# Ordering of the second LayerNorm's high/low split between the Scalar and Vector engines in a hand-synchronised attention + MoE kernel

A Trainium2 kernel in raw Bass, reviewed for correctness before it was run.

## The reference

~~~python
import numpy as np
import jax
import jax.numpy as jnp
def _softmax(x, axis=-1):
    return jax.nn.softmax(x, axis=axis)
def _gelu(x):
    return jax.nn.gelu(x, approximate=True)
def _silu(x):
    return jax.nn.silu(x)
def _sigmoid(x):
    return jax.nn.sigmoid(x)
def _layernorm(x, axis=-1, eps=1e-05):
    m = jnp.mean(x, axis=axis, keepdims=True)
    v = jnp.var(x, axis=axis, keepdims=True)
    return (x - m) / jnp.sqrt(v + eps)
def _scatter_add(tgt, idx, src, axis=0):
    return tgt.at[idx].add(src)
def _segment_sum(src, seg, n):
    return jax.ops.segment_sum(src, seg, n)
kernel_name = 'mk_seq_preln_d1_jaxref_r8_290538'
def setup_inputs(seed: int=0):
    np.random.seed(seed)
    _w = jnp.asarray
    def _L0_attn_setup():
        import jax, jax.numpy as jnp
        import numpy as np
        NUM_HEADS = 16
        EPS = 1e-06
        def _split_heads(t, h):
            b, s, d = t.shape
            return t.reshape(b, s, h, d // h).transpose(0, 2, 1, 3)
        key = jax.random.key(seed)
        ks = jax.random.split(key, 6)
        b, s, d = (4, 512, 128)
        scale = 1.0 / np.sqrt(d)
        return {'x': jax.random.normal(ks[0], (b, s, d), dtype=jnp.float32), 'wq': jax.random.normal(ks[1], (d, d), dtype=jnp.float32) * scale, 'wk': jax.random.normal(ks[2], (d, d), dtype=jnp.float32) * scale, 'wv': jax.random.normal(ks[3], (d, d), dtype=jnp.float32) * scale, 'wo': jax.random.normal(ks[4], (d, d), dtype=jnp.float32) * scale, 'bo': jnp.zeros((d,), dtype=jnp.float32)}
    _L0_attn_in = _L0_attn_setup()
    def _L0_ffn_setup():
        import jax, jax.numpy as jnp
        import numpy as np
        S, B, H, F, E, K = (256, 2, 128, 256, 8, 2)
        def _moe_forward(hidden_states, router_w, w1, b1, w2, b2):
            s, b, h = hidden_states.shape
            T = s * b
            x = hidden_states.reshape(T, h)
            logits = jnp.einsum('th,eh->te', x, router_w)
            topk_logits, topk_idx = jax.lax.top_k(logits, K)
            probs = jax.nn.softmax(topk_logits, axis=-1)
            combine = jnp.zeros((T, E), dtype=x.dtype)
            combine = combine.at[jnp.arange(T)[:, None], topk_idx].add(probs.astype(x.dtype))
            hmid = jnp.einsum('th,efh->etf', x, w1) + b1[:, None, :]
            hmid = jax.nn.gelu(hmid, approximate=False)
            y = jnp.einsum('etf,ehf->eth', hmid, w2) + b2[:, None, :]
            out = jnp.einsum('eth,te->th', y, combine)
            return out.reshape(s, b, h)
        key = jax.random.key(seed)
        ks = jax.random.split(key, 6)
        std = 0.02
        return {'hidden_states': jax.random.normal(ks[0], (S, B, H), dtype=jnp.float32), 'router_w': jax.random.normal(ks[1], (E, H), dtype=jnp.float32) * std, 'w1': jax.random.normal(ks[2], (E, F, H), dtype=jnp.float32) * (1.0 / np.sqrt(H)), 'b1': jnp.zeros((E, F), dtype=jnp.float32), 'w2': jax.random.normal(ks[3], (E, H, F), dtype=jnp.float32) * (1.0 / np.sqrt(F)), 'b2': jnp.zeros((E, H), dtype=jnp.float32)}
    _L0_ffn_in = _L0_ffn_setup()
    _d = {'L0_attn_x': _L0_attn_in['x'], 'L0_attn_wq': _L0_attn_in['wq'], 'L0_attn_wk': _L0_attn_in['wk'], 'L0_attn_wv': _L0_attn_in['wv'], 'L0_attn_wo': _L0_attn_in['wo'], 'L0_attn_bo': _L0_attn_in['bo'], 'L0_ffn_router_w': _L0_ffn_in['router_w'], 'L0_ffn_w1': _L0_ffn_in['w1'], 'L0_ffn_b1': _L0_ffn_in['b1'], 'L0_ffn_w2': _L0_ffn_in['w2'], 'L0_ffn_b2': _L0_ffn_in['b2']}
    _x0 = _d['L0_attn_x']
    _d['L0_attn_x'] = jax.random.normal(jax.random.fold_in(jax.random.key(seed), 1), (4, 1024, 128), dtype=_x0.dtype)
    del _x0
    return _d
def reference(L0_attn_x, L0_attn_wq, L0_attn_wk, L0_attn_wv, L0_attn_wo, L0_attn_bo, L0_ffn_router_w, L0_ffn_w1, L0_ffn_b1, L0_ffn_w2, L0_ffn_b2):
    def _L0_attn_ref(x, wq, wk, wv, wo, bo):
        import jax, jax.numpy as jnp
        import numpy as np
        NUM_HEADS = 16
        EPS = 1e-06
        def _split_heads(t, h):
            b, s, d = t.shape
            return t.reshape(b, s, h, d // h).transpose(0, 2, 1, 3)
        h = NUM_HEADS
        q = _split_heads(x @ wq.T, h)
        k = _split_heads(x @ wk.T, h)
        v = _split_heads(x @ wv.T, h)
        qf = jax.nn.elu(q) + 1.0
        kf = jax.nn.elu(k) + 1.0
        k_sum = jnp.sum(kf, axis=-2)
        denom = jnp.sum(qf * k_sum[:, :, None, :], axis=-1, keepdims=True) + EPS
        kv = jnp.einsum('bhsd,bhse->bhde', kf, v)
        q_kv = jnp.einsum('bhsd,bhde->bhse', qf, kv)
        out = q_kv / denom
        b, _, s, dh = out.shape
        out = out.transpose(0, 2, 1, 3).reshape(b, s, h * dh)
        return out @ wo.T + bo
    def _L0_ffn_ref(hidden_states, router_w, w1, b1, w2, b2):
        import jax, jax.numpy as jnp
        import numpy as np
        S, B, H, F, E, K = (256, 2, 128, 256, 8, 2)
        def _moe_forward(hidden_states, router_w, w1, b1, w2, b2):
            s, b, h = hidden_states.shape
            T = s * b
            x = hidden_states.reshape(T, h)
            logits = jnp.einsum('th,eh->te', x, router_w)
            topk_logits, topk_idx = jax.lax.top_k(logits, K)
            probs = jax.nn.softmax(topk_logits, axis=-1)
            combine = jnp.zeros((T, E), dtype=x.dtype)
            combine = combine.at[jnp.arange(T)[:, None], topk_idx].add(probs.astype(x.dtype))
            hmid = jnp.einsum('th,efh->etf', x, w1) + b1[:, None, :]
            hmid = jax.nn.gelu(hmid, approximate=False)
            y = jnp.einsum('etf,ehf->eth', hmid, w2) + b2[:, None, :]
            out = jnp.einsum('eth,te->th', y, combine)
            return out.reshape(s, b, h)
        return _moe_forward(hidden_states, router_w, w1, b1, w2, b2)
    x = L0_attn_x
    x = x + _L0_attn_ref(_layernorm(x, axis=-1), L0_attn_wq, L0_attn_wk, L0_attn_wv, L0_attn_wo, L0_attn_bo)
    x = x + _L0_ffn_ref(_layernorm(x, axis=-1), L0_ffn_router_w, L0_ffn_w1, L0_ffn_b1, L0_ffn_w2, L0_ffn_b2)
    return x
_drawn_inputs = setup_inputs
def setup_inputs(seed=0):
    import zlib
    import numpy as np
    out = dict(_drawn_inputs(seed))
    spreads = {'L0_attn_bo': (0.0, 0.1), 'L0_ffn_b1': (0.0, 0.1), 'L0_ffn_b2': (0.0, 0.1)}
    factors = {}
    for name, (base, spread) in spreads.items():
        noise = np.random.default_rng([zlib.crc32(name.encode()), seed]).standard_normal(out[name].shape)
        drawn = base * np.exp(spread * noise) if base else spread * noise
        out[name] = jnp.asarray(drawn.astype(out[name].dtype))
    for name, factor in factors.items():
        out[name] = (out[name] * factor).astype(out[name].dtype)
    return out
~~~

## The kernel before

This version failed with a data race:

~~~text
PsumBankConflict: PSUM bank conflict (core 0): DVE READ(work0) and the earlier Activation READ(work0) both use PSUM bank 0, partitions 0-31, and nothing orders them: the earlier instruction is Activation instruction #13 and engine DVE is only synchronized with Activation instructions through #12. Two engines may not access one 2048-byte PSUM bank within the same 32-partition quadrant at the same time, reads included and whether or not their bytes overlap (here partitions 0-127 on Activation and 0-127 on DVE): the bank is one single-ported RAM per partition and the hardware does not arbitrate. On trn2 the NEFF runs to completion and NRT reports TRAINIUM_NC_ERROR_TYPE_PSUM_COLLISION (NRT_EXEC_COMPLETED_WITH_ERR, code 1004), a colliding read can return corrupted data and a colliding Activation or DVE write is mostly dropped; measured for every pairing of a PE write, an Activation read or write and a DVE read or write in one block, clean across quadrants and across banks. Order the two with a semaphore wait, or put them on different banks. (neuron-cc's scheduler fences such pairs, in a pass concourse does not run; Tile serializes the accesses to each PSUM bank.)
Prior Instruction I-607 : ACT Activation out=[dt.float32@xn2T_set:[[1024, 128], [1, 512]]] in=[dt.float32@work0_set:[[512, 128], [1, 512]], 0, 1, 0] func=ActivationFunctionType.Copy  update:S[xn2T_done]++1
[cut]
~~~

~~~python
from contextlib import ExitStack
import concourse.bass as bass
from concourse import mybir
P = 128
F32 = mybir.dt.float32
F32R = mybir.dt.float32r
ALU = mybir.AluOpType
ACT = mybir.ActivationFunctionType
AX_X = mybir.AxisListType.X
ds = bass.ds
LN_EPS = 1e-5
DEN_EPS = 1e-6
BELOW_ALL = -3.0e38
def attention_moe_program(nc, x, wqT, wkvT, woT, bo, routerT, w1T, b1T, w2T, b2T, out):
    B, S, D = x.shape
    E = routerT.shape[1]
    F = w1T.shape[1] // E
    FC = F // P
    TPB = S // P
    HALF = TPB // 2
    NH = 16
    DH = D // NH
    HW = HALF * P
    assert D == P and HW == 512 and TPB * E <= P
    with ExitStack() as ctx:
        def sb(name, shape, dt=F32):
            return ctx.enter_context(nc.sbuf_tensor(name, shape, dt))
        def ps(name, shape):
            return ctx.enter_context(nc.psum_tensor(name, shape, F32))
        def sem(name):
            return ctx.enter_context(nc.semaphore(name))
        wq_sb = sb("wq_sb", [P, D])
        wkv_sb = sb("wkv_sb", [P, 2, D])
        wo_sb = sb("wo_sb", [P, D])
        bo_sb = sb("bo_sb", [P, D])
        router_sb = sb("router_sb", [P, E])
        w1_sb = sb("w1_sb", [P, E * F])
        w1_hi = sb("w1_hi", [P, E * F], F32R)
        w1_lo = sb("w1_lo", [P, E * F], F32R)
        b1_sb = sb("b1_sb", [P, E * FC])
        w2_sb = sb("w2_sb", [P, E * FC, D])
        b2_sb = sb("b2_sb", [P, E])
        ident = sb("ident", [P, P])
        head_mask = sb("head_mask", [P, P])
        head_cols = sb("head_cols", [P, NH])
        rank = sb("rank", [P, TPB, E])
        minus_half = sb("minus_half", [P, TPB])
        x_sb = sb("x_sb", [P, B * TPB * D])
        ln1_parts = sb("ln1_parts", [P, TPB, 6])
        ln1_mv = sb("ln1_mv", [P, TPB, 2])
        ln1_ve = sb("ln1_ve", [P, TPB])
        ln1_rstd = sb("ln1_rstd", [P, TPB])
        xn1 = sb("xn1", [P, TPB, D])
        xn1T = sb("xn1T", [P, 2, HW])
        exp_q = sb("exp_q", [P, 2, HW])
        qfT = sb("qfT", [P, 2, HW])
        exp_k = sb("exp_k", [P, 2, HW])
        kf = sb("kf", [P, TPB, D])
        v_ones = sb("v_ones", [P, TPB, D + 4])
        kv_heads = sb("kv_heads", [P, D])
        ksum_heads = sb("ksum_heads", [P, NH])
        den = sb("den", [P, TPB * NH])
        rden = sb("rden", [P, TPB, NH])
        att = sb("att", [P, TPB, D])
        attT = sb("attT", [P, 2, HW])
        ln2_parts = sb("ln2_parts", [P, TPB, 6])
        ln2_mv = sb("ln2_mv", [P, TPB, 2])
        ln2_ve = sb("ln2_ve", [P, TPB])
        ln2_rstd = sb("ln2_rstd", [P, TPB])
        xn2 = sb("xn2", [P, TPB, D])
        xn2T = sb("xn2T", [P, TPB * P])
        xn2_hi = sb("xn2_hi", [P, B * TPB * P], F32R)
        xn2_lo = sb("xn2_lo", [P, B * TPB * P], F32R)
        logits = sb("logits", [P, TPB, E])
        rt_a = sb("rt_a", [P, TPB, E])
        rt_b = sb("rt_b", [P, TPB, E])
        first = sb("first", [P, TPB, E])
        second = sb("second", [P, TPB, E])
        top1 = sb("top1", [P, TPB])
        top2 = sb("top2", [P, TPB])
        best = sb("best", [P, TPB])
        gap = sb("gap", [P, TPB])
        tanh_gap = sb("tanh_gap", [P, TPB])
        prob1 = sb("prob1", [P, TPB])
        prob2 = sb("prob2", [P, TPB])
        combine = sb("combine", [P, TPB, E])
        combineT = sb("combineT", [TPB * E, P])
        combine_all = sb("combine_all", [P, 2, E, HW])
        hidden = sb("hidden", [P, 2, FC, HW])
        scaled = sb("scaled", [P, 2, HW])
        acc = sb("acc", [P, 2, HW])
        combine_dram = nc.dram_tensor("combine_dram", [B * TPB * E, P], F32, kind="Internal").ap()
        work = [ps("work0", [P, 512]), ps("work1", [P, 512])]
        kv_ps = ps("kv_ps", [P, 512])
        h_ps = [[ps(f"h_ps{s}{c}", [P, 512]) for c in range(FC)] for s in range(2)]
        y_ps = ps("y_ps", [P, 512])
        den_ps = kv_ps[:, 256:256 + TPB * NH]
        logit_ps = kv_ps[:, 384:384 + TPB * E]
        combT_ps = kv_ps[0:TPB * E, 0:P]
        NAMES = """w_attn w_moe x_in consts zeros
            split passed
            ln1_parts_done ln1_mv_done ln1_ve_done ln1_rstd_done xn1_done xn1T_ps xn1T_done bo_added
            q_ps exp_q_done exp_q_min qf_done k_ps exp_k_done exp_k_min kf_done v_ps v_done
            kv_sum kv_done num_ps den_done rden_done att_done attT_ps attT_done x1_ps x1_done
            ln2_parts_done ln2_mv_done ln2_ve_done ln2_rstd_done xn2_done xn2T_ps xn2_hi_done xn2T_done xn2_lo_done
            logit_done route gap_done tanh_done combine_done combT_done combT_copied comb_stored comb_in
            h_done gelu_done y_done scaled_done acc_done outT_done out_done out_stored""".split()
        s = {n: sem(n) for n in NAMES}
        def wait_apart(eng, name, value):
            eng.wait_ge(s[name], value)
            eng.sem_inc(s["passed"], 1)
        def token_cols(b, j, n):
            return ds((b * TPB + j) * P, n * P)
        x_dram = x.rearrange("b (p j) d -> b p (j d)", j=TPB)
        out_dram = out.rearrange("b (p j) d -> b p (j d)", j=TPB)
        def load_x(sp, b):
            if isinstance(b, int):
                src = x_dram[b]
            else:
                src = x_dram[ds(b, 1)].rearrange("o p n -> (o p) n")
            sp.dma_start(x_sb[:, token_cols(b, 0, TPB)], src).then_inc(s["x_in"], 16)
        def spread_combine(sp, b, half):
            src = combine_dram[ds(b * (TPB * E) + half * HALF * E, HALF * E), :]
            src = src.rearrange("(j e) p -> e j p", e=E)
            for e in range(E):
                sp.dma_start(combine_all[:, half, e, :].rearrange("q (j p) -> q j p", p=P),
                             src[e:e + 1].broadcast_to([P, HALF, P])).then_inc(s["comb_in"], 16)
        def store_out(sp, b, half):
            sp.wait_ge(s["out_done"], b * 2 + half + 1)
            if isinstance(b, int):
                dst = out_dram[b][:, half * HALF * D:(half + 1) * HALF * D]
            else:
                dst = out_dram[ds(b, 1)].rearrange("o p n -> (o p) n")[:, half * HALF * D:(half + 1) * HALF * D]
            sp.dma_start(dst, x_sb[:, token_cols(b, half * HALF, HALF)]).then_inc(s["out_stored"], 16)
        def store_combine(sp, b):
            sp.wait_ge(s["combT_copied"], b + 1)
            sp.dma_start(combine_dram[ds(b * (TPB * E), TPB * E), :], combineT[:, :]).then_inc(s["comb_stored"], 16)
            sp.wait_ge(s["comb_stored"], b * 16 + 16)
        def dve_ln_stats(dve, b, which):
            src_cols = x_sb
            parts, mv = (ln1_parts, ln1_mv) if which == 1 else (ln2_parts, ln2_mv)
            for j in range(TPB):
                last = nc.vector.bn_stats(parts[:, j, :], src_cols[:, token_cols(b, j, 1)])
            last.then_inc(s[f"ln{which}_parts_done"], 1)
            wait_apart(dve, f"ln{which}_parts_done", b + 1)
            for j in range(TPB):
                last = nc.vector.bn_aggr(mv[:, j, :], parts[:, j, :])
            last.then_inc(s[f"ln{which}_mv_done"], 1)
        def pool_rstd(pool, b, which):
            mv, ve, rstd = (ln1_mv, ln1_ve, ln1_rstd) if which == 1 else (ln2_mv, ln2_ve, ln2_rstd)
            wait_apart(pool, f"ln{which}_mv_done", b + 1)
            nc.gpsimd.tensor_scalar(ve[:, :], mv[:, :, 1], LN_EPS, None, ALU.add).then_inc(s[f"ln{which}_ve_done"], 1)
            pool.wait_ge(s[f"ln{which}_ve_done"], b + 1)
            nc.gpsimd.tensor_tensor(rstd[:, :], ve[:, :], minus_half[:, :], ALU.pow).then_inc(s[f"ln{which}_rstd_done"], 1)
        def dve_ln_apply(dve, b, which):
            mv, rstd, xn, done = (ln1_mv, ln1_rstd, xn1, "xn1_done") if which == 1 else (ln2_mv, ln2_rstd, xn2, "xn2_done")
            dve.wait_ge(s[f"ln{which}_rstd_done"], b + 1)
            for j in range(TPB):
                last = nc.vector.tensor_scalar(xn[:, j, :], x_sb[:, token_cols(b, j, 1)], mv[:, j, 0:1], rstd[:, j:j + 1],
                                               ALU.subtract, ALU.mult)
                if j % HALF == HALF - 1:
                    last.then_inc(s[done], 1)
        def pe_transpose_half(dst, src, half):
            for j in range(HALF):
                last = nc.tensor.transpose(dst[:, j * P:(j + 1) * P], src[:, half * HALF + j, :], ident[:, :])
            return last
        class Pe:
            def __init__(self, pe, b):
                self.pe, self.b = pe, b
            def norm1_transposed(self, h):
                pe, b = self.pe, self.b
                pe.wait_ge(s["xn1_done"], b * 2 + h + 1)
                if not isinstance(b, int) or b > 0:
                    pe.wait_ge(s["xn2_lo_done"], b * 2 - 1 + h)
                    pe.wait_ge(s["xn2T_done"], b * 2 - 1 + h)
                pe_transpose_half(work[h], xn1, h).then_inc(s["xn1T_ps"], 1)
            def queries(self, h):
                pe, b = self.pe, self.b
                pe.wait_ge(s["xn1T_done"], b * 2 + h + 1)
                nc.tensor.matmul(work[h][:, :], wq_sb[:, :], xn1T[:, h, :], start=True, stop=True).then_inc(s["q_ps"], 1)
            def keys(self, h):
                pe, b = self.pe, self.b
                pe.wait_ge(s["qf_done"], b * 2 + h + 1)
                for j in range(HALF):
                    last = nc.tensor.matmul(work[h][:, j * P:(j + 1) * P], xn1T[:, h, j * P:(j + 1) * P], wkv_sb[:, 0, :],
                                            start=True, stop=True)
                last.then_inc(s["k_ps"], 1)
            def values(self, h):
                pe, b = self.pe, self.b
                pe.wait_ge(s["kf_done"], b * 2 + h + 1)
                for j in range(HALF):
                    last = nc.tensor.matmul(work[h][:, j * P:(j + 1) * P], xn1T[:, h, j * P:(j + 1) * P], wkv_sb[:, 1, :],
                                            start=True, stop=True)
                last.then_inc(s["v_ps"], 1)
            def kv_sums(self):
                pe, b = self.pe, self.b
                pe.wait_ge(s["v_done"], b * 2 + 2)
                if not isinstance(b, int) or b > 0:
                    pe.wait_ge(s["combT_copied"], b)
                for j in range(TPB):
                    last = nc.tensor.matmul(kv_ps[:, 0:D + 1], kf[:, j, :], v_ones[:, j, 0:D + 1],
                                            start=(j == 0), stop=(j == TPB - 1))
                last.then_inc(s["kv_sum"], 1)
            def numerators(self, h):
                pe, b = self.pe, self.b
                pe.wait_ge(s["kv_done"], b + 1)
                for j in range(HALF):
                    t = h * HALF + j
                    q = qfT[:, h, j * P:(j + 1) * P]
                    nc.tensor.matmul(den_ps[:, t * NH:(t + 1) * NH], q, ksum_heads[:, :], start=True, stop=True)
                    last = nc.tensor.matmul(work[h][:, j * P:(j + 1) * P], q, kv_heads[:, :], start=True, stop=True)
                last.then_inc(s["num_ps"], 1)
            def att_transposed(self, h):
                pe, b = self.pe, self.b
                pe.wait_ge(s["att_done"], b * 2 + h + 1)
                pe_transpose_half(work[h], att, h).then_inc(s["attT_ps"], 1)
            def out_projection(self, h):
                pe, b = self.pe, self.b
                pe.wait_ge(s["attT_done"], b * 2 + h + 1)
                for j in range(HALF):
                    last = nc.tensor.matmul(work[h][:, j * P:(j + 1) * P], attT[:, h, j * P:(j + 1) * P], wo_sb[:, :],
                                            start=True, stop=True)
                last.then_inc(s["x1_ps"], 1)
            def norm2_transposed(self, h):
                pe, b = self.pe, self.b
                pe.wait_ge(s["xn2_done"], b * 2 + h + 1)
                pe_transpose_half(work[h], xn2, h).then_inc(s["xn2T_ps"], 1)
            def router(self):
                pe, b = self.pe, self.b
                pe.wait_ge(s["xn2T_done"], b * 2 + 2)
                for t in range(TPB):
                    last = nc.tensor.matmul(logit_ps[:, t * E:(t + 1) * E], xn2T[:, t * P:(t + 1) * P], router_sb[:, :],
                                            start=True, stop=True)
                last.then_inc(s["logit_done"], 1)
            def combine_transposed(self):
                pe, b = self.pe, self.b
                wait_apart(pe, "combine_done", b + 1)
                nc.tensor.transpose(combT_ps, combine[:, :, :].rearrange("p j e -> p (j e)"), ident[:, :])\
                    .then_inc(s["combT_done"], 1)
        class Act:
            def __init__(self, act, b):
                self.act, self.b = act, b
            def norm1_copy(self, h):
                self.act.wait_ge(s["xn1T_ps"], self.b * 2 + h + 1)
                nc.scalar.activation(xn1T[:, h, :], work[h][:, :], ACT.Copy).then_inc(s["xn1T_done"], 1)
            def exp_queries(self, h):
                self.act.wait_ge(s["q_ps"], self.b * 2 + h + 1)
                nc.scalar.activation(exp_q[:, h, :], work[h][:, :], ACT.Exp).then_inc(s["exp_q_done"], 1)
            def exp_keys(self, h):
                self.act.wait_ge(s["k_ps"], self.b * 2 + h + 1)
                nc.scalar.activation(exp_k[:, h, :], work[h][:, :], ACT.Exp).then_inc(s["exp_k_done"], 1)
            def values_copy(self, h):
                self.act.wait_ge(s["v_ps"], self.b * 2 + h + 1)
                nc.scalar.activation(v_ones[:, h * HALF:(h + 1) * HALF, 0:D],
                                     work[h][:, :].rearrange("p (j d) -> p j d", d=D), ACT.Copy).then_inc(s["v_done"], 1)
            def att_copy(self, h):
                self.act.wait_ge(s["attT_ps"], self.b * 2 + h + 1)
                nc.scalar.activation(attT[:, h, :], work[h][:, :], ACT.Copy).then_inc(s["attT_done"], 1)
            def norm2_copies(self, h):
                self.act.wait_ge(s["xn2T_ps"], self.b * 2 + h + 1)
                nc.scalar.activation(xn2_hi[:, token_cols(self.b, h * HALF, HALF)], work[h][:, :], ACT.Copy)\
                    .then_inc(s["xn2_hi_done"], 1)
                nc.scalar.activation(xn2T[:, h * HW:(h + 1) * HW], work[h][:, :], ACT.Copy).then_inc(s["xn2T_done"], 1)
            def tanh(self):
                self.act.wait_ge(s["gap_done"], self.b + 1)
                nc.scalar.activation(tanh_gap[:, :], gap[:, :], ACT.Tanh, scale=0.5).then_inc(s["tanh_done"], 1)
            def combine_copy(self):
                self.act.wait_ge(s["combT_done"], self.b + 1)
                if not isinstance(self.b, int) or self.b > 0:
                    self.act.wait_ge(s["comb_stored"], self.b * 16)
                nc.scalar.activation(combineT[:, :], combT_ps, ACT.Copy).then_inc(s["combT_copied"], 1)
        def pool_clamp(pool, b, which, h):
            buf = exp_q if which == "q" else exp_k
            wait_apart(pool, f"exp_{which}_done", b * 2 + h + 1)
            nc.gpsimd.tensor_scalar(buf[:, h, :], buf[:, h, :], 1.0, None, ALU.min).then_inc(s[f"exp_{which}_min"], 1)
        def pool_add_bo(pool, b):
            pool.wait_ge(s["xn1_done"], b * 2 + 2)
            for j in range(TPB):
                cols = x_sb[:, token_cols(b, j, 1)]
                last = nc.gpsimd.tensor_tensor(cols, cols, bo_sb[:, :], ALU.add)
            last.then_inc(s["bo_added"], 1)
        def dve_features(dve, b, which, h):
            buf, dst, done = (exp_q, qfT[:, h, :], "qf_done") if which == "q" else (exp_k, kf[:, h * HALF:(h + 1) * HALF, :], "kf_done")
            dve.wait_ge(s[f"exp_{which}_min"], b * 2 + h + 1)
            src, e = work[h][:, :], buf[:, h, :]
            if which == "k":
                dst = dst.rearrange("p j d -> p (j d)")
            nc.vector.scalar_tensor_tensor(dst, src, 0.0, e, ALU.max, ALU.add).then_inc(s[done], 1)
        def dve_kv(dve, b):
            dve.wait_ge(s["kv_sum"], b + 1)
            nc.vector.tensor_tensor(kv_heads[:, :], kv_ps[:, 0:D], head_mask[:, :], ALU.mult)
            nc.vector.tensor_scalar(ksum_heads[:, :], head_cols[:, :], kv_ps[:, D:D + 1], None, ALU.mult).then_inc(s["kv_done"], 1)
        def dve_den(dve, b):
            dve.wait_ge(s["num_ps"], b * 2 + 2)
            nc.vector.tensor_scalar(den[:, :], den_ps, DEN_EPS, None, ALU.add).then_inc(s["den_done"], 1)
            dve.wait_ge(s["den_done"], b + 1)
            nc.vector.reciprocal(rden[:, :, :].rearrange("p j n -> p (j n)"), den[:, :]).then_inc(s["rden_done"], 1)
            dve.wait_ge(s["rden_done"], b + 1)
        def dve_att(dve, b, h):
            r = rden[:, h * HALF:(h + 1) * HALF, :].rearrange("p j n -> p (j n)").unsqueeze(2).broadcast_to([P, HALF * NH, DH])
            nc.vector.tensor_tensor(att[:, h * HALF:(h + 1) * HALF, :].rearrange("p j (n e) -> p (j n) e", e=DH),
                                    work[h][:, :].rearrange("p (m e) -> p m e", e=DH), r, ALU.mult).then_inc(s["att_done"], 1)
        def dve_x1(dve, b, h):
            dve.wait_ge(s["x1_ps"], b * 2 + h + 1)
            if h == 0:
                dve.wait_ge(s["bo_added"], b + 1)
            cols = x_sb[:, token_cols(b, h * HALF, HALF)]
            nc.vector.tensor_tensor(cols, work[h][:, :], cols, ALU.add).then_inc(s["x1_done"], 1)
        def dve_norm2_lo(dve, b, h):
            cols = token_cols(b, h * HALF, HALF)
            dve.wait_ge(s["xn2_hi_done"], b * 2 + h + 1)
            nc.vector.tensor_tensor(xn2_lo[:, cols], work[h][:, :], xn2_hi[:, cols].bitcast(F32), ALU.subtract)\
                .then_inc(s["xn2_lo_done"], 1)
        ROUTE = 14
        def dve_route(dve, b):
            count = [0]
            def landed(ins):
                count[0] += 1
                ins.then_inc(s["route"], 1)
                dve.wait_ge(s["route"], b * ROUTE + count[0])
            def over_experts(a):
                return a[:, :].unsqueeze(2).broadcast_to([P, TPB, E])
            V = nc.vector
            dve.wait_ge(s["logit_done"], b + 1)
            landed(V.tensor_copy(logits[:, :, :].rearrange("p j e -> p (j e)"), logit_ps))
            def choose(values, top, chosen):
                landed(V.reduce_max(top[:, :], values[:, :, :], AX_X))
                landed(V.tensor_tensor(rt_a[:, :, :], values[:, :, :], over_experts(top), ALU.is_equal))
                landed(V.tensor_tensor(rt_a[:, :, :], rt_a[:, :, :], rank[:, :, :], ALU.mult))
                landed(V.reduce_max(best[:, :], rt_a[:, :, :], AX_X))
                landed(V.tensor_tensor(chosen[:, :, :], rt_a[:, :, :], over_experts(best), ALU.is_equal))
            choose(logits, top1, first)
            landed(V.scalar_tensor_tensor(rt_b[:, :, :], first[:, :, :], BELOW_ALL, logits[:, :, :], ALU.mult, ALU.add))
            choose(rt_b, top2, second)
            V.tensor_tensor(gap[:, :], top1[:, :], top2[:, :], ALU.subtract).then_inc(s["gap_done"], 1)
            dve.wait_ge(s["tanh_done"], b + 1)
            V.tensor_scalar(prob1[:, :], tanh_gap[:, :], 0.5, 0.5, ALU.mult, ALU.add)
            landed(V.tensor_scalar(prob2[:, :], tanh_gap[:, :], -0.5, 0.5, ALU.mult, ALU.add))
            V.tensor_tensor(first[:, :, :], first[:, :, :], over_experts(prob1), ALU.mult)
            landed(V.tensor_tensor(second[:, :, :], second[:, :, :], over_experts(prob2), ALU.mult))
            V.tensor_tensor(combine[:, :, :], first[:, :, :], second[:, :, :], ALU.add).then_inc(s["combine_done"], 1)
            assert count[0] == ROUTE
        def pe_hidden(pe, b, h, e):
            n = (b * 2 + h) * E + e
            if e == 0:
                pe.wait_ge(s["xn2_lo_done"], b * 2 + h + 1)
            if h or e or not isinstance(b, int) or b:
                pe.wait_ge(s["gelu_done"], (n - 1) * FC)
            cols = token_cols(b, h * HALF, HALF)
            for c in range(FC):
                w = slice((e * FC + c) * P, (e * FC + c + 1) * P)
                dst = h_ps[e % 2][c][:, :]
                nc.tensor.matmul(dst, w1_hi[:, w], xn2_hi[:, cols], start=True, stop=False)
                nc.tensor.matmul(dst, w1_lo[:, w], xn2_hi[:, cols], start=False, stop=False)
                nc.tensor.matmul(dst, w1_hi[:, w], xn2_lo[:, cols], start=False, stop=True).then_inc(s["h_done"], 1)
        def act_gelu(act, b, h, e):
            n = (b * 2 + h) * E + e
            if h or e or not isinstance(b, int) or b:
                act.wait_ge(s["y_done"], n - 1)
            for c in range(FC):
                act.wait_ge(s["h_done"], n * FC + c + 1)
                i = e * FC + c
                nc.scalar.activation(hidden[:, e % 2, c, :], h_ps[e % 2][c][:, :], ACT.Gelu, bias=b1_sb[:, i:i + 1])\
                    .then_inc(s["gelu_done"], 1)
        def pe_output(pe, b, h, e):
            n = (b * 2 + h) * E + e
            pe.wait_ge(s["scaled_done"], n)
            if h == 1 and e == 1:
                pe.wait_ge(s["out_done"], b * 2 + 1)
            if h == 0 and e == 0:
                pe.wait_ge(s["out_done"], b * 2)
            for c in range(FC):
                pe.wait_ge(s["gelu_done"], n * FC + c + 1)
                last = nc.tensor.matmul(y_ps[:, :], w2_sb[:, e * FC + c, :], hidden[:, e % 2, c, :],
                                        start=(c == 0), stop=(c == FC - 1))
            last.then_inc(s["y_done"], 1)
        def dve_scale(dve, b, h, e):
            n = (b * 2 + h) * E + e
            dve.wait_ge(s["y_done"], n + 1)
            if e == 0:
                dve.wait_ge(s["comb_in"], (b * 2 + h + 1) * E * 16)
            if e in (1, 2) and (h > 0 or not isinstance(b, int) or b > 0):
                dve.wait_ge(s["acc_done"], (b * 2 + h) * (E - 1))
            if e > 2:
                dve.wait_ge(s["acc_done"], (b * 2 + h) * (E - 1) + e - 2)
            dst = acc[:, h, :] if e == 0 else scaled[:, e % 2, :]
            nc.vector.scalar_tensor_tensor(dst, y_ps[:, :], b2_sb[:, e:e + 1], combine_all[:, h, e, :], ALU.add, ALU.mult)\
                .then_inc(s["scaled_done"], 1)
        def pool_sum(pool, b, h, e):
            if e == 0:
                return
            pool.wait_ge(s["scaled_done"], (b * 2 + h) * E + e + 1)
            if e > 1:
                pool.wait_ge(s["acc_done"], (b * 2 + h) * (E - 1) + e - 1)
            nc.gpsimd.tensor_tensor(acc[:, h, :], acc[:, h, :], scaled[:, e % 2, :], ALU.add).then_inc(s["acc_done"], 1)
        def pe_out_transposed(pe, b, h):
            pe.wait_ge(s["acc_done"], (b * 2 + h + 1) * (E - 1))
            pe.wait_ge(s["scaled_done"], (b * 2 + h + 1) * E + 1 - h)
            for j in range(HALF):
                last = nc.tensor.transpose(y_ps[:, j * P:(j + 1) * P], acc[:, h, j * P:(j + 1) * P], ident[:, :])
            last.then_inc(s["outT_done"], 1)
        def dve_out(dve, b, h):
            dve.wait_ge(s["outT_done"], b * 2 + h + 1)
            cols = x_sb[:, token_cols(b, h * HALF, HALF)]
            nc.vector.tensor_tensor(cols, y_ps[:, :], cols, ALU.add).then_inc(s["out_done"], 1)
        block = ctx.enter_context(nc.Block())
        @block.sync
        def _(sp):
            load_x(sp, 0)
            for dst, src in ((wq_sb[:, :], wqT), (wkv_sb[:, :, :].rearrange("p a d -> p (a d)"), wkvT), (wo_sb[:, :], woT),
                             (bo_sb[:, :], bo.rearrange("(o d) -> o d", o=1).broadcast_to([P, D])), (router_sb[:, :], routerT)):
                sp.dma_start(dst, src).then_inc(s["w_attn"], 16)
            sp.dma_start(w1_sb[:, :], w1T).then_inc(s["w_moe"], 16)
            for dst, src in ((b1_sb[:, :], b1T), (w2_sb[:, :, :].rearrange("p a d -> p (a d)"), w2T), (b2_sb[:, :], b2T)):
                sp.dma_start(dst, src).then_inc(s["w_moe"], 16)
            sp.wait_ge(s["x_in"], 16)
            load_x(sp, 1)
            store_combine(sp, 0)
            spread_combine(sp, 0, 0)
            spread_combine(sp, 0, 1)
            with sp.Fori(1, B - 1) as b:
                sp.wait_ge(s["x_in"], b * 16 + 16)
                load_x(sp, b + 1)
                store_combine(sp, b)
                for half in range(2):
                    sp.wait_ge(s["scaled_done"], ((b - 1) * 2 + half + 1) * E)
                    spread_combine(sp, b, half)
                    store_out(sp, b - 1, half)
            store_combine(sp, B - 1)
            for half in range(2):
                sp.wait_ge(s["scaled_done"], ((B - 2) * 2 + half + 1) * E)
                spread_combine(sp, B - 1, half)
                store_out(sp, B - 2, half)
            for half in range(2):
                store_out(sp, B - 1, half)
            sp.wait_ge(s["out_stored"], 2 * B * 16)
        @block.gpsimd
        def _(pool):
            g = nc.gpsimd
            g.memset(ident[:, :], 0.0)
            g.memset(head_mask[:, :], 1.0)
            g.memset(head_cols[:, :], 1.0)
            g.memset(minus_half[:, :], -0.5)
            for e in range(E):
                g.memset(rank[:, :, e], float(E - e))
            g.memset(v_ones[:, :, D:D + 1], 1.0).then_inc(s["zeros"], 1)
            pool.wait_ge(s["zeros"], 1)
            g.affine_select(out=ident[:, :], in_=ident[:, :], compare_op=ALU.not_equal, fill=1.0, base=0,
                            pattern=[[-1, P]], channel_multiplier=1)
            m = head_mask[:, :].rearrange("p (n e) -> p n e", e=DH)
            g.affine_select(out=m, in_=m, compare_op=ALU.is_ge, fill=0.0, base=0,
                            pattern=[[-DH, NH], [0, DH]], channel_multiplier=1)
            g.affine_select(out=head_cols[:, :], in_=head_cols[:, :], compare_op=ALU.is_ge, fill=0.0, base=0,
                            pattern=[[-DH, NH]], channel_multiplier=1).then_inc(s["zeros"], 1)
            pool.wait_ge(s["zeros"], 2)
            g.affine_select(out=m, in_=m, compare_op=ALU.is_ge, fill=0.0, base=DH - 1,
                            pattern=[[DH, NH], [0, DH]], channel_multiplier=-1)
            g.affine_select(out=head_cols[:, :], in_=head_cols[:, :], compare_op=ALU.is_ge, fill=0.0, base=DH - 1,
                            pattern=[[DH, NH]], channel_multiplier=-1).then_inc(s["consts"], 1)
            def experts(b_moe, b_att):
                for i in range(2 * E):
                    if b_att is not None:
                        if i == 0:
                            pool_rstd(pool, b_att, 1)
                        if i == 2:
                            pool_clamp(pool, b_att, "q", 0)
                            pool_clamp(pool, b_att, "q", 1)
                        if i == 4:
                            pool_clamp(pool, b_att, "k", 0)
                            pool_clamp(pool, b_att, "k", 1)
                        if i == 6:
                            pool_add_bo(pool, b_att)
                        if i == 9:
                            pool_rstd(pool, b_att, 2)
                    pool_sum(pool, b_moe, *divmod(i, E))
            pool.wait_ge(s["w_attn"], 80)
            pool_rstd(pool, 0, 1)
            for which in "qk":
                pool_clamp(pool, 0, which, 0)
                pool_clamp(pool, 0, which, 1)
            pool_add_bo(pool, 0)
            pool_rstd(pool, 0, 2)
            with pool.Fori(1, B) as b:
                experts(b - 1, b)
            experts(B - 1, None)
        @block.scalar
        def _(act):
            act.wait_ge(s["w_moe"], 64)
            nc.scalar.activation(w1_hi[:, :], w1_sb[:, :], ACT.Copy).then_inc(s["split"], 1)
            def experts(b_moe, b_att, more):
                a = Act(act, b_att)
                for i in range(2 * E):
                    if i + 1 < 2 * E:
                        act_gelu(act, b_moe, *divmod(i + 1, E))
                    elif more:
                        act_gelu(act, b_moe + 1, 0, 0)
                    if b_att is None:
                        continue
                    for h in range(2):
                        if i == 1:
                            a.norm1_copy(h)
                        if i == 2:
                            a.exp_queries(h)
                        if i == 4:
                            a.exp_keys(h)
                        if i == 5:
                            a.values_copy(h)
                        if i == 8:
                            a.att_copy(h)
                        if i == 10:
                            a.norm2_copies(h)
                    if i == 12:
                        a.tanh()
                    if i == 13:
                        a.combine_copy()
            a = Act(act, 0)
            for step in (a.norm1_copy, a.exp_queries, a.exp_keys, a.values_copy, a.att_copy, a.norm2_copies):
                step(0)
                step(1)
            a.tanh()
            a.combine_copy()
            act_gelu(act, 0, 0, 0)
            with act.Fori(1, B) as b:
                experts(b - 1, b, True)
            experts(B - 1, None, False)
        @block.vector
        def _(dve):
            def norm2_stats(b):
                wait_apart(dve, "x1_done", b * 2 + 2)
                dve_ln_stats(dve, b, 2)
            def experts(b_moe, b_att):
                for i in range(2 * E):
                    h, e = divmod(i, E)
                    dve_scale(dve, b_moe, h, e)
                    if h == 1 and e == 0:
                        dve_out(dve, b_moe, 0)
                    if b_att is None:
                        continue
                    if i == 0:
                        wait_apart(dve, "x_in", b_att * 16 + 16)
                        dve_ln_stats(dve, b_att, 1)
                        dve_ln_apply(dve, b_att, 1)
                    if i == 3:
                        dve_features(dve, b_att, "q", 0)
                        dve_features(dve, b_att, "q", 1)
                    if i == 4:
                        dve_features(dve, b_att, "k", 0)
                        dve_features(dve, b_att, "k", 1)
                    if i == 6:
                        dve_kv(dve, b_att)
                    if i == 7:
                        dve_den(dve, b_att)
                        dve_att(dve, b_att, 0)
                        dve_att(dve, b_att, 1)
                    if i == 8:
                        dve_x1(dve, b_att, 0)
                        dve_x1(dve, b_att, 1)
                    if i == 9:
                        norm2_stats(b_att)
                        dve_ln_apply(dve, b_att, 2)
                    if i == 10:
                        dve_norm2_lo(dve, b_att, 0)
                        dve_norm2_lo(dve, b_att, 1)
                    if i == 11:
                        dve_route(dve, b_att)
                dve_out(dve, b_moe, 1)
            dve.wait_ge(s["consts"], 1)
            dve.wait_ge(s["x_in"], 16)
            dve_ln_stats(dve, 0, 1)
            dve_ln_apply(dve, 0, 1)
            dve.wait_ge(s["split"], 1)
            nc.vector.tensor_tensor(w1_lo[:, :], w1_sb[:, :], w1_hi[:, :].bitcast(F32), ALU.subtract).then_inc(s["split"], 1)
            for which in "qk":
                dve_features(dve, 0, which, 0)
                dve_features(dve, 0, which, 1)
            dve_kv(dve, 0)
            dve_den(dve, 0)
            dve_att(dve, 0, 0)
            dve_att(dve, 0, 1)
            dve_x1(dve, 0, 0)
            dve_x1(dve, 0, 1)
            norm2_stats(0)
            dve_ln_apply(dve, 0, 2)
            dve_norm2_lo(dve, 0, 0)
            dve_norm2_lo(dve, 0, 1)
            dve_route(dve, 0)
            with dve.Fori(1, B) as b:
                experts(b - 1, b)
            experts(B - 1, None)
        @block.tensor
        def _(pe):
            def experts(b_moe, b_att, more):
                a = Pe(pe, b_att)
                for i in range(2 * E):
                    h, e = divmod(i, E)
                    if i + 1 < 2 * E:
                        pe_hidden(pe, b_moe, *divmod(i + 1, E))
                    elif more:
                        pe_hidden(pe, b_moe + 1, 0, 0)
                    if b_att is not None:
                        for g in range(2):
                            if i == 4:
                                a.keys(g)
                            if i == 7:
                                a.numerators(g)
                            if i == 8:
                                a.att_transposed(g)
                        if i == 13:
                            a.combine_transposed()
                    pe_output(pe, b_moe, h, e)
                    if h == 1 and e == 0:
                        pe_out_transposed(pe, b_moe, 0)
                    if b_att is not None:
                        for g in range(2):
                            if i == 1:
                                a.norm1_transposed(g)
                            if i == 2:
                                a.queries(g)
                            if i == 5:
                                a.values(g)
                            if i == 8:
                                a.out_projection(g)
                            if i == 10:
                                a.norm2_transposed(g)
                        if i == 6:
                            a.kv_sums()
                        if i == 11:
                            a.router()
                pe_out_transposed(pe, b_moe, 1)
            pe.wait_ge(s["consts"], 1)
            pe.wait_ge(s["w_attn"], 80)
            a = Pe(pe, 0)
            for step in (a.norm1_transposed, a.queries, a.keys, a.values):
                step(0)
                step(1)
            a.kv_sums()
            for step in (a.numerators, a.att_transposed, a.out_projection, a.norm2_transposed):
                step(0)
                step(1)
            a.router()
            a.combine_transposed()
            pe.wait_ge(s["w_moe"], 64)
            pe.wait_ge(s["split"], 2)
            pe_hidden(pe, 0, 0, 0)
            with pe.Fori(1, B) as b:
                experts(b - 1, b, True)
            experts(B - 1, None, False)
def kernel(L0_attn_x, L0_attn_wq, L0_attn_wk, L0_attn_wv, L0_attn_wo, L0_attn_bo,
           L0_ffn_router_w, L0_ffn_w1, L0_ffn_b1, L0_ffn_w2, L0_ffn_b2):
    import numpy as np
    import concourse.bacc as bacc
    from concourse.bass_utils import run_bass_kernel_spmd
    def c(a):
        return np.ascontiguousarray(a)
    x = np.asarray(L0_attn_x)
    E, F, D = L0_ffn_w1.shape
    FC = F // P
    arrays = {
        "x": c(x),
        "wqT": c(np.asarray(L0_attn_wq).T),
        "wkvT": c(np.concatenate([np.asarray(L0_attn_wk).T, np.asarray(L0_attn_wv).T], axis=1)),
        "woT": c(np.asarray(L0_attn_wo).T),
        "bo": c(L0_attn_bo),
        "routerT": c(np.asarray(L0_ffn_router_w).T),
        "w1T": c(np.asarray(L0_ffn_w1).transpose(2, 0, 1).reshape(D, E * F)),
        "b1T": c(np.asarray(L0_ffn_b1).reshape(E, FC, P).transpose(2, 0, 1).reshape(P, E * FC)),
        "w2T": c(np.asarray(L0_ffn_w2).reshape(E, D, FC, P).transpose(3, 0, 2, 1).reshape(P, E * FC * D)),
        "b2T": c(np.asarray(L0_ffn_b2).T),
    }
    nc = bacc.Bacc("TRN2", target_bir_lowering=False, num_devices=1)
    args = [nc.dram_tensor(f"in_{n}", a.shape, mybir.dt.from_np(a.dtype), kind="ExternalInput").ap()
            for n, a in arrays.items()]
    out = nc.dram_tensor("out", x.shape, F32, kind="ExternalOutput").ap()
    attention_moe_program(nc, *args, out)
    r = run_bass_kernel_spmd(nc, [{f"in_{n}": a for n, a in arrays.items()}], core_ids=[0])
    return r.results[0]["out"]
~~~

## The change

The kernel runs linear attention and a top-2 MoE for four batches, pipelining attention of batch b with the experts of batch b-1 on hand-placed semaphores. After the second LayerNorm, ACT copies the transposed activations out of PSUM twice, as an fp32r high part and as a plain fp32 copy, and DVE subtracts to form the low part. The change makes DVE's subtraction wait for the second ACT copy, so that the two engines no longer read one PSUM bank at the same time.

~~~diff
--- before.py
+++ after.py
@@ -307,9 +307,9 @@
             cols = x_sb[:, token_cols(b, h * HALF, HALF)]
             nc.vector.tensor_tensor(cols, work[h][:, :], cols, ALU.add).then_inc(s["x1_done"], 1)
         def dve_norm2_lo(dve, b, h):
             cols = token_cols(b, h * HALF, HALF)
-            dve.wait_ge(s["xn2_hi_done"], b * 2 + h + 1)
+            dve.wait_ge(s["xn2T_done"], b * 2 + h + 1)
             nc.vector.tensor_tensor(xn2_lo[:, cols], work[h][:, :], xn2_hi[:, cols].bitcast(F32), ALU.subtract)\
                 .then_inc(s["xn2_lo_done"], 1)
         ROUTE = 14
         def dve_route(dve, b):
~~~

## The check

The check is the build for the chip, then a run in the instruction-level simulator with its race detector on. The run must end, and the outputs must be finite and agree with the reference within bounds. The ways it can end:

A. it passes
B. a data race: two accesses to the same memory (SBUF, PSUM or DRAM) that nothing orders, a PSUM bank conflict among them
C. a semaphore race: a wait that different increments can meet, or an increment or clear that is not ordered with a wait and can change what the wait sees
D. deadlock or hang: instructions wait on each other for ever, whether the build finds the cycle, the simulator stops, or the run times out
E. NaN or inf turns up in an output or on the way
F. wrong values: finite, but they differ from the reference by more than the check allows
G. a read of memory that was never written or still holds another tile's data, or an access out of bounds
H. the build refuses the kernel: no space, an operand or instruction that the hardware rules do not allow, or a check of the builder such as low-precision accumulation
I. the chip stops the program with an error

## The review, before the run

**The changed wait.** ACT's order in `norm2_copies` is hi0, T0, hi1, T1. `dve.wait_ge(s["xn2T_done"], b * 2 + h + 1)` therefore puts DVE behind both ACT reads of `work[h]`. It also covers the earlier write of `xn2_hi`, because ACT completes in order. `xn2T_done` rises by two per batch, so the counts match on every trip. Neither ACT copy depends on `xn2_lo`, so no cycle arises. `xn2_hi_done` now has no waiter, which is harmless.

**`work[h]`, other steps.**
- PE's next write waits for both `xn2_lo_done` and `xn2T_done` at `b * 2 - 1 + h`.
- In the q and k steps DVE reads after ACT through Pool (`exp_*_done`, then `exp_*_min`), and PE rewrites after `qf_done` or `kf_done`.
- Values, numerators, att and x1 are closed by `v_done`, `att_done`, `attT_done` and `xn2_done`.

**`kv_ps`.** This bank holds sums, den, logits and combT.
- `kv_done` precedes the den writes.
- `att_done` follows the den read and precedes the router.
- `combine_done` follows the logits read and precedes combT.
- `combT_copied >= b` precedes the next sums.

**`y_ps`, `h_ps`.**
- Output n waits for `scaled_done >= n`.
- The two output transposes wait for 16m+9 and 16m+16 scales, and `out_done` guards the following output.
- Hidden n reuses the bank of n-2 after `gelu_done >= (n-1)*2`.

**SBUF reuse.**
- `hidden` is guarded by `y_done >= n-1`, and `scaled` by `acc_done` up to e-2.
- `acc` is guarded through PE order and `y_done`.
- `combineT` is guarded by `comb_stored`.
- `x_sb`, `xn2_hi` and `xn2_lo` have one slot per batch.

**Deadlock.** Steps i = 0 to 15 were walked on four engines. The tight spots are i=8 (output transpose before x1) and i=11 to 13 (route, tanh, combine). All resolve. `ROUTE` counts 1+5+1+5+1+1 = 14. `out_stored` is 8 stores × 16 = 128.

**Numerics and reads.** The layouts (j*P+p columns, j*E+e rows), the tanh form of the two-way softmax and the block-diagonal kv are consistent with the reference. No unwritten column is read.

**DMA semaphores: the least trusted place.** `x_in` is paced: SP waits for the previous load before issuing the next. `comb_stored` is waited at once. `w_attn` (80) and `w_moe` (64) are waited only at their totals.

`comb_in` is different. For batch 0, SP issues `spread_combine(sp, 0, 0)` and `spread_combine(sp, 0, 1)` back to back. That is 16 DMAs of +16 on one semaphore. DVE's first scale waits `s["comb_in"], (b * 2 + h + 1) * E * 16`, which is 128 out of a possible 256. Nothing waits on `comb_in` between the halves.

The Trainium skill, "DMA: Bandwidth & Descriptors", says that up to 16 engines post their own share of a DMA's increments and that DMAs of one issuer need not complete in order. It warns that two DMAs in flight on one semaphore can meet a wait meant for the first. Here part of half 1's counts can stand in for a late engine of half 0.

The loop has the same shape. Spread (b,0) is issued once `scaled_done` reaches (2b-1)*8. Spread (b,1) follows at 2b*8, and at that moment DVE may still be waiting for (2b+1)*128 on behalf of spread (b,0). The `scaled_done` wait protects the buffer `combine_all`, but it does not tell the increments apart. One semaphore per half would make each wait unambiguous, since spread (b,half) follows consumption of (b-1,half).

The earlier run stopped at the first `dve_norm2_lo`, before any spread. That run therefore gives no evidence that this wait is accepted. If the detector assumes that DMAs of one queue complete in order, the kernel should pass.

**Chances.** A 38%, B 6%, C 48%, D 2%, E 1%, F 3%, G 1%, H 0.5%, I 0.5%.

Forecast: C

## The result

The version failed with a semaphore race.

~~~text
SemaphoreRace: DVE (I-1122) waits for semaphore $152 comb_in >= 128, which can be met by SP (I-67) (incremented it to 16), SP (I-68) (incremented it to 32), SP (I-69) (incremented it to 48), SP (I-70) (incremented it to 64), SP (I-71) (incremented it to 80), SP (I-72) (incremented it to 96), SP (I-73) (incremented it to 112), SP (I-74) (incremented it to 128) and also by SP (I-75) (incremented it to 144), SP (I-76) (incremented it to 160), SP (I-77) (incremented it to 176), SP (I-78) (incremented it to 192), SP (I-79) (incremented it to 208), SP (I-80) (incremented it to 224), SP (I-81) (incremented it to 240), SP (I-82) (incremented it to 256): on hardware the wait may pass after either.
~~~

## The repair

A later version passed the same check. Against the failing version:

~~~diff
--- before.py
+++ after.py
@@ -103,7 +103,7 @@
             q_ps exp_q_done exp_q_min qf_done k_ps exp_k_done exp_k_min kf_done v_ps v_done
             kv_sum kv_done num_ps den_done rden_done att_done attT_ps attT_done x1_ps x1_done
             ln2_parts_done ln2_mv_done ln2_ve_done ln2_rstd_done xn2_done xn2T_ps xn2_hi_done xn2T_done xn2_lo_done
-            logit_done route gap_done tanh_done combine_done combT_done combT_copied comb_stored comb_in
+            logit_done route gap_done tanh_done combine_done combT_done combT_copied comb_stored comb_in0 comb_in1
             h_done gelu_done y_done scaled_done acc_done outT_done out_done out_stored""".split()
         s = {n: sem(n) for n in NAMES}
         def wait_apart(eng, name, value):
@@ -124,7 +124,7 @@
             src = src.rearrange("(j e) p -> e j p", e=E)
             for e in range(E):
                 sp.dma_start(combine_all[:, half, e, :].rearrange("q (j p) -> q j p", p=P),
-                             src[e:e + 1].broadcast_to([P, HALF, P])).then_inc(s["comb_in"], 16)
+                             src[e:e + 1].broadcast_to([P, HALF, P])).then_inc(s[f"comb_in{half}"], 16)
         def store_out(sp, b, half):
             sp.wait_ge(s["out_done"], b * 2 + half + 1)
             if isinstance(b, int):
@@ -378,7 +378,7 @@
             n = (b * 2 + h) * E + e
             dve.wait_ge(s["y_done"], n + 1)
             if e == 0:
-                dve.wait_ge(s["comb_in"], (b * 2 + h + 1) * E * 16)
+                dve.wait_ge(s[f"comb_in{h}"], (b + 1) * E * 16)
             if e in (1, 2) and (h > 0 or not isinstance(b, int) or b > 0):
                 dve.wait_ge(s["acc_done"], (b * 2 + h) * (E - 1))
             if e > 2:
~~~

## Why

**The fault.** All spreads of the combine weights count on one semaphore. `spread_combine` issues E = 8 DMAs, and each ends in `.then_inc(s["comb_in"], 16)`. For batch 0 SP runs `spread_combine(sp, 0, 0)` and `spread_combine(sp, 0, 1)` one after the other, with no wait between them. That puts 16 DMAs in flight, worth 256 counts.

DVE's first expert step waits with `dve.wait_ge(s["comb_in"], (b * 2 + h + 1) * E * 16)`. For b = 0 and h = 0 this is 1 × 8 × 16 = 128. The wait is meant to say that half 0 has landed.

**The message.** The tool lists 16 SP instructions. I-67 to I-74 carry the count to 128 and are the eight DMAs of half 0. I-75 to I-82 carry it from 144 to 256 and are the eight of half 1. Nothing holds the second eight back until DVE has passed its wait, so their increments can help fill the 128.

The wait at issue is `comb_in >= 128`, which only the (0, 0) half uses. The Trainium skill's "DMA: Bandwidth & Descriptors" gives the mechanism: a DMA posts its increments engine by engine, and completion is not first-in, first-out for one issuer.

**The repair.** `comb_in` becomes `comb_in0` and `comb_in1`, the DMA increments `s[f"comb_in{half}"]`, and DVE waits on `s[f"comb_in{h}"]` for `(b + 1) * E * 16`. The target changes because each semaphore now gets 128 per batch instead of 256.

For batch 0 exactly eight DMAs feed `comb_in0` before the wait for 128, so the wait needs every one of them. The next increments of `comb_in0` come from the spread of (1, 0). SP issues that spread only after `sp.wait_ge(s["scaled_done"], ((b - 1) * 2 + half + 1) * E)`, which is 8 for b = 1 and half 0. The first of those eight scales stands behind the `comb_in0` wait, so that wait has already passed.

Half 1 works the same way with 16, and so does the tail for batch B - 1. This is a cure: each wait now has one possible set of increments. No extra stall between the halves is needed.

**The same shape in the loop.** In the failing version the spread of (b, 1) could add to `comb_in` while DVE still waited for (2b + 1) × 128 on behalf of (b, 0). The repair removes this too. The failing run stopped at the first wait, so whether the tool would have reported the later ones is not run.

**What is unrelated.** The reviewed change, from `xn2_hi_done` to `xn2T_done` in `dve_norm2_lo`, touches neither `comb_in` nor its waits. The failing run did not report the earlier PSUM conflict again, and the passing version keeps the new wait unchanged. The shared `comb_in` was already in the version before the change, whose run stopped on that PSUM conflict first.

The evidence does not show whether stale weights would actually have been read.

## On a chip

The fault can do harm on a chip: DVE may pass its wait and read parts of `combine_all` for half 0 that have not landed, which gives wrong values without an error. This rests on the Trainium skill's "DMA: Bandwidth & Descriptors", which reports stale partitions on trn2 when two DMAs in flight shared a semaphore. How often this kernel would hit the window is not shown: no run on a chip is printed, and the hidden and output matmuls of the first expert also run before that wait's consumer.

## The review in hindsight

The review was right in both letter and place. The deciding step was to count what can be in flight against what the wait asks for: "That is 16 DMAs of +16 on one semaphore", and a wait for "128 out of a possible 256". It also saw that the `scaled_done` wait "protects the buffer `combine_all`, but it does not tell the increments apart". It proposed one semaphore per half, which is the repair that later passed.

It was also sound in not taking the earlier run as clearance. In DVE's program `dve_norm2_lo` for batch 0 comes before the first `dve_scale`, and the earlier run had stopped there.

The forecast was held loosely, at 48% against 38% for a pass, because of the open question whether the detector treats DMAs of one queue as finishing in order. The tool's text answers it: all sixteen DMAs come from SP, and the later eight still count as able to meet the wait.

## What to carry to other kernels

For every wait on a DMA semaphore, add up all the increments that can be issued before that wait passes. If the sum exceeds the target, and the later DMAs are not held back until the earlier ones' full count has arrived (as SP's own wait does for `x_in` here), later DMAs can stand in for a late earlier one, even when one engine issued them all. Give each group in flight its own semaphore, and check that the next group on that semaphore is held back until the previous group's full count has been waited for, as here by something that follows the wait. When a run stopped early on another fault, re-check the waits that lie beyond that point, since that run did not test them.
